# A change to a kernel

A Trainium2 kernel in raw Bass. Each change is traced through the code before it is run; then its result is given, and at the end why.

## The inputs

The reference program's inputs, by name, type and shape:

~~~text
x: float32 [4, 512, 512]
cond_2048: float32 [4, 512]
pos_BxS: int32 [4, 512]
mask_1x1xSxS_ff0: float32 [1, 1, 512, 512]
L0_cond_Wqkv: float32 [1536, 512]
L0_cond_q_bias: float32 [512]
L0_cond_v_bias: float32 [512]
L0_cond_scale_mul_log: float32 [1, 16, 1, 1]
L0_cond_Wproj: float32 [512, 512]
L0_cond_bproj: float32 [512]
L0_cond_Wada: float32 [3072, 512]
L0_cond_bada: float32 [3072]
L0_cond_Wfc1: float32 [2048, 512]
L0_cond_bfc1: float32 [2048]
L0_cond_Wfc2: float32 [512, 2048]
L0_cond_bfc2: float32 [512]
L1_cond_W_ada: float32 [1024, 512]
L1_cond_b_ada: float32 [1024]
L1_cond_Wq: float32 [512, 512]
L1_cond_Wkd: float32 [128, 512]
L1_cond_Wku: float32 [128, 128]
L1_cond_Wvu: float32 [128, 128]
L1_cond_Wo: float32 [512, 512]
L2_cond_ln1_w: float32 [512]
L2_cond_ln1_tw: float32 [512, 512]
L2_cond_ln2_w: float32 [512]
L2_cond_ln2_tw: float32 [512, 512]
L2_cond_Wq: float32 [512, 512]
L2_cond_Wk: float32 [64, 512]
L2_cond_Wv: float32 [64, 512]
L2_cond_Wo: float32 [512, 512]
L2_cond_Wg: float32 [2048, 512]
L2_cond_Wu: float32 [2048, 512]
L2_cond_Wd: float32 [512, 2048]
L3_cond_W1: float32 [8, 64, 256]
L3_cond_b1: float32 [8, 256]
L3_cond_W2: float32 [8, 256, 64]
L3_cond_b2: float32 [8, 64]
L3_cond_emb_W: float32 [512, 1024]
L3_cond_emb_b: float32 [1024]
L3_cond_ln_g: float32 [512]
L3_cond_ln_b: float32 [512]
L3_cond_out_W: float32 [512, 512]
L3_cond_out_b: float32 [512]
~~~

## The kernel

This version passes the check below. Parts that the changes do not touch are left out, as marked.

~~~python
from contextlib import ExitStack
import numpy as np
import concourse.bass as bass
from concourse import mybir
F32 = mybir.dt.float32
F32R = mybir.dt.float32r
I32 = mybir.dt.int32
ALU = mybir.AluOpType
ACT = mybir.ActivationFunctionType
AX = mybir.AxisListType
P = 128
B, T, C = 4, 512, 512
NT = T // P
NK = C // P
HID = 2048
BLK = 256
BIG = 3.0e38
(L0_SCALE1, L0_SHIFT1, L0_SCALE2, L0_SHIFT2, L1_SCALE, L1_SHIFT, L2_SCALE1, L2_SCALE2,
 L3_SCALE, L3_SHIFT) = range(10)
NMOD = 10
MOD_COND = (0, 1, 2, 3, 8, 9)
def f32(ap):
    return ap.bitcast(F32)
class Scope:
    def __init__(self, nc, ctx, tag):
        self.nc, self.ctx, self.tag, self.sems = nc, ctx, tag, []
    def sb(self, name, shape, dt=F32):
        return self.ctx.enter_context(self.nc.sbuf_tensor(f"{self.tag}_{name}", shape, dt))
    def ps(self, name, shape, dt=F32):
        return self.ctx.enter_context(self.nc.psum_tensor(f"{self.tag}_{name}", shape, dt))
    def sem(self, name):
        self.sems.append(self.ctx.enter_context(self.nc.semaphore(f"{self.tag}_{name}")))
        return self.sems[-1]
# ... lines 34 to 39 left out
def rsqrt_guess(v, y, x, a, it, magic=0x5F3759DF):
    v.tensor_scalar(it, x.bitcast(I32), 1, None, ALU.logical_shift_right)
    v.drain()
    v.tensor_scalar(y.bitcast(I32), it, -1.0, float(magic), ALU.mult, ALU.add)
    v.drain()
def rsqrt_newton(v, y, x, a, it):
    v.tensor_tensor(a, y, y, ALU.mult)
    v.drain()
    v.scalar_tensor_tensor(a, a, -0.5, x, ALU.mult, ALU.mult)
    v.drain()
    v.scalar_tensor_tensor(y, a, 1.5, y, ALU.add, ALU.mult)
# ... lines 51 to 53 left out
    for _ in range(3):
        rsqrt_newton(v, *tiles)
def passes(hi_l, lo_l, hi_r, lo_r):
# ... lines 57 to 76 stand in the diff
        small_in, x_in, silu_done, mod_mm, gam_mm = (
            S.sem(n) for n in ("small_in", "x_in", "silu_done", "mod_mm", "gam_mm"))
        mod_read = S.sem("mod_read")
        id_zero, id_done, rows_done, rows_out, tabs = (
            S.sem(n) for n in ("id_zero", "id_done", "rows_done", "rows_out", "tabs"))
# ... lines 82 to 96 stand in the diff
                sp.wait_ge(rows_done, 4)
                sp.dma_start(D["gam_rows"].rearrange("g b c -> b g c"), grow[:]).then_inc(rows_out, 16)
                sp.wait_ge(rows_out, 16)
# ... lines 100 to 103 left out
                pool.wait_ge(id_zero, 1)
                pool.affine_select(out=R.ident[:], in_=R.ident[:], compare_op=ALU.not_equal, fill=1.0,
                                   base=0, pattern=[[-1, P]], channel_multiplier=1).then_inc(id_done, 1)
# ... lines 107 to 135 stand in the diff
            def _(v):
                v.wait_ge(id_done, 1)
                v.tensor_copy(R.identr[:], R.ident[:])
# ... lines 139 to 161 stand in the diff
                    v.drain()
                    v.tensor_tensor(grow[:, 2 * i + 1], grow[:, 2 * i], brow[:, i], ALU.mult).then_inc(rows_done, 1)
        S.close()
# ... lines 165 to 167 left out
class Attn:
    def __init__(self, tag, D, NG, nk, eps, rms, scale, chunks_by_tile, masked, rope, gamma):
        self.tag, self.D, self.NG, self.nk, self.eps, self.rms = tag, D, NG, nk, eps, rms
        self.scale, self.masked, self.rope, self.gamma = scale, masked, rope, gamma
# ... lines 172 to 182 left out
def attention(nc, R, D, L, scale_g, shift_g):
    U, NG, QW, KW, SW, NO = L.U, L.NG, L.QW, L.KW, L.SW, L.NO
    QKW = QW + KW
    QKV = QW + KW + L.VW
    HD = L.D
# ... lines 188 to 190 left out
    NP = 8
# ... lines 192 to 197 left out
    is0, is1, is2 = L is L0, L is L1, L is L2
    NS = 2 if is2 else 3
    VS = 2
    VALL = P if is1 else HD
    NSH = 2 if is0 else 1
    with ExitStack() as ctx:
        S = Scope(nc, ctx, L.tag)
# ... lines 205 to 219 left out
        NR = 2 if is0 else NG
        raw = S.sb("raw", [P, NT, NR, QKW])
# ... lines 222 to 229 left out
        prob = S.sb("prob", [P, NP, T])
# ... lines 231 to 236 left out
        mod = S.sb("mod", [P, 2, NK])
        nmin = S.sb("nmin", [P, NP])
        ssum = S.sb("ssum", [P, NP])
        rinv = S.sb("rinv", [P, NP])
        stage = prob[:, 0:8].rearrange("p s t -> p (s t)").rearrange("p (r w) -> p r w", w=WCH)
        if L.masked:
            mask = S.sb("mask", [P, NT, T])
        beat = S.sb("beat", [P, NP])
        if is0:
            qb = S.sb("qb", [P, C])
            G = S.sb("G", [P, C])
            bG = S.sb("bG", [P, C])
            nrm = S.sb("nrm", [P, 4, 4 * 8])
            sq = xn[:].rearrange("p r c -> p (r c)").rearrange("p (t w) -> p t w", w=QKW)
        if L.rope:
            NTAB = NT if is1 else B * NT
            cosF = S.sb("cosF", [P, NTAB, HD])
            sinS = S.sb("sinS", [P, NTAB, HD])
            rot = S.sb("rot", [P, NT, QKW])
# ... lines 256 to 261 stand in the diff
            invf = S.sb("invf", [P, HD // 2])
            half = HD // 2
            ang = prob[:, 0, :].rearrange("p (t h) -> p t h", h=half)
            trn = prob[:, 1, :].rearrange("p (t h) -> p t h", h=half)
            red = prob[:, 2, :].rearrange("p (t h) -> p t h", h=half)
            cosr = prob[:, 3, :].rearrange("p (t h) -> p t h", h=half)
        psS = [S.ps(f"psS{i}", [P, 512]) for i in range(NS)]
        psT = [S.ps(f"psT{i}", [P, 512]) for i in range(2)]
        psO = [S.ps(f"psO{i}", [P, 512]) for i in range(NO)]
        psA = [S.ps(f"psA{i}", [P, 512]) for i in range(2)]
        w_in = [S.sem("w_in0"), S.sem("w_in1")]
        w_hi, w_lo, small_in = (S.sem(n) for n in ("w_hi", "w_lo", "small_in"))
        xn_done, lnT_done, hf_done, hT_done = (S.sem(n) for n in ("xn_done", "lnT_done", "hf_done", "hT_done"))
        proj_done, raw_done, st_done, kst_done = (S.sem(n) for n in ("proj_done", "raw_done", "st_done", "kst_done"))
        qT_mm, kT_mm, qT_done, kT_done = (S.sem(n) for n in ("qT_mm", "kT_mm", "qT_done", "kT_done"))
        s_done, min_done, exp_done, rinv_done, p_done = (
            S.sem(n) for n in ("s_done", "min_done", "exp_done", "rinv_done", "p_done"))
        pT_mm, pT_act, pT_dve, pv_done, oh_done, ol_done = (
            S.sem(n) for n in ("pT_mm", "pT_act", "pT_dve", "pv_done", "oh_done", "ol_done"))
        out_mm, out_done, g_in, xg_done = (S.sem(n) for n in ("out_mm", "out_done", "g_in", "xg_done"))
        ck_mm, ckh_done, ckl_done, tab_dve, tab_act, v_mm, v_done = (
            S.sem(n) for n in ("ck_mm", "ckh_done", "ckl_done", "tab_dve", "tab_act", "v_mm", "v_done"))
# ... lines 284 to 294 left out
        def s_bank(n):
            n = n % NTILE
            return NS - 2 if n == NTILE - 1 and NTILE % NS else n % NS
        def since(n):
            return next(d for d in range(1, NTILE) if s_bank(n - d) == s_bank(n))
        def w3(w, off, n, k):
            return w[:, off + k * n:off + (k + 1) * n]
        def jobs(n, first, more):
            hg, s = divmod(n, GS)
            todo = []
            if hg < NG:
                if is0:
                    g, x = divmod(PROJ_AT.get((hg if hg >= NG - 2 else 0, s), -1), NT)
                    if g >= 0 and (more or hg + g < NG):
                        todo.append(("proj", hg + g, x))
                if is0 and (more or hg + 1 < NG) and s in V_AT:
                    todo.append(("v", hg + 1, V_AT.index(s)))
                if not is0 and more and hg == NG - 1:
                    if 0 <= s - PROJ0 < NT:
# ... lines 314 to 319 stand in the diff
                todo.append(("ck", 0, 0))
            if not first and n in OUT_AT or n - NTILE in OUT_AT:
                todo.append(("out", 0, OUT_AT.index(n % NTILE)))
            if hg < NG and (more or hg < NG - 1):
                if not is0 and s == GS - 5:
                    todo += [("k", hg + 1, i) for i in range(L.nks)]
                if s >= GS - 4:
                    todo.append(("q", hg + 1, s - (GS - 4)))
                    if is0:
                        todo.append(("k", hg + 1, s - (GS - 4)))
            return todo
        START = ([("norm", 0, t) for t in range(NT)] + ([("ck", 0, 0)] if is1 else [])
# ... lines 332 to 334 left out
                 + ([] if is0 else [("k", 0, i) for i in range(L.nks)]))
# ... lines 336 to 343 left out
        def steps(first, more):
            before = [] if first else [((kind, hg - NG, x), i) for (kind, hg, x), i in banked(first, True, False)[-1]]
            for n, todo in enumerate(banked(first, more, not more)):
                m = n - LAG
                yield n, todo, before, None if (first and m < 0) or m > NTILE + CL else m
                before = todo
        with nc.Block() as block:
            @block.sync
            def _(sp):
                if is0:
                    sp.dma_start(mask[:], D["attn_bias"].rearrange("(t p) k -> p t k", p=P)).then_inc(small_in, 16)
                    sp.dma_start(qb[:], bcast_rows(D["q_bias"])).then_inc(small_in, 16)
                elif is1:
                    sp.dma_start(mask[:], D["sparse_mask"].rearrange("(t p) k -> p t k", p=P)).then_inc(small_in, 16)
# ... lines 358 to 362 left out
                    sp.wait_ge(tab_dve, 3)
                for i, (o, n) in enumerate(chunks):
# ... lines 365 to 370 stand in the diff
                            sp.wait_ge(out_done, NT * b)
                        sp.dma_start(G[:], bcast_rows(D["gam_rows"][0, b])).then_inc(g_in, 16)
                        sp.dma_start(bG[:], bcast_rows(D["gam_rows"][1, b])).then_inc(g_in, 16)
            @block.tensor
            def _(pe):
                freed = {0: [], 1: []}
# ... lines 377 to 381 left out
                def latent(bn, ps):
                    pe.wait_ge(hT_done, NT * (bn + 1))
                    for k in range(NK):
                        for i, (l, r) in enumerate(passes(wh, wl, hTh, hTl)):
# ... lines 386 to 417 left out
                def head_transposes(src, ps, done):
                    for t in range(NT):
                        mm = pe.transpose(ps[0:SW, t * P:(t + 1) * P].bitcast(F32R), src[:, t, :], R.identr[:])
                    mm.then_inc(done, 1)
                def out_projection(bo, t, ps):
                    pe.wait_ge(ol_done, NG * NO * (bo + 1))
                    for k in range(NK):
                        for i, (l, r) in enumerate(passes(oTh, oTl, wh, wl)):
                            mm = pe.matmul(ps[:], l[:, k, t * P:(t + 1) * P], w3(r, o_wo, C, k),
                                           start=(k == 0 and i == 0), stop=(k == NK - 1 and i == 2))
                    mm.then_inc(out_mm, 1)
                def run(job, i, b, bn, bo):
                    kind, hg, x = job
                    g = b * NG + hg
                    for w in freed[i]:
                        pe.wait_ge(*w)
# ... lines 434 to 439 stand in the diff
                    elif kind == "proj":
                        project(b, hg, x, psA[i])
                        freed[i] = [(raw_done, NRAW * (g if is0 else bn) + (x + 1))]
                    elif kind == "v":
                        project_v(hg, x, psA[i])
                        freed[i] = [(v_done, 2 * g + (x + 1))]
                    elif kind == "kv":
                        project_kv(bn, x, psA[i])
                        freed[i] = [(raw_done, NRAW * bn + (NT + x + 1))]
                    elif kind == "k":
                        if is0:
                            head_transposes(stack[:, :, x % 2, 1, :], psA[i], kT_mm)
                        else:
                            pe.wait_ge(kst_done, g + 1)
                            head_transposes(kst[:, :, x, :], psA[i], kT_mm)
# ... lines 455 to 462 left out
                def scores(b, n, first):
                    u, j = divmod(n, 4)
                    hg, qt = divmod(u, NT)
                    g = b * NG + hg
                    if qt == 0:
# ... lines 468 to 470 left out
                        elif j == 0:
                            pe.wait_ge(kT_done, L.nks * (g + 1))
                    if n >= since(n) or not first:
                        pe.wait_ge(min_done, b * NTILE + (n - since(n) + 1))
# ... lines 475 to 487 left out
                def transposes(b, m, first):
# ... lines 489 to 491 left out
                    qt = m // 4 % NT
# ... lines 493 to 496 left out
                def weigh(b, u, first):
                    hg, qt = divmod(u % U, NT)
# ... lines 499 to 539 left out
            def _(act):
                def norm_evacuate(bn, t, ps):
                    act.wait_ge(lnT_done, NT * bn + (t + 1))
                    for k in range(NK):
                        bias = R.zero[:] if is2 else mod[:, 1, k:k + 1]
                        op = act.activation(xn[:, t % XS, k * P:(k + 1) * P], ps[:, k * P:(k + 1) * P], ACT.Identity,
                                            bias=bias, scale=mod[:, 0, k:k + 1])
                    op.then_inc(hf_done, 1)
                def raw_copy(b, hg, t, ps, start):
# ... lines 549 to 556 left out
                    if is0:
                        act.activation(raw[:, t, hg % 2, :], ps[:, 0:QKW], ACT.Copy).then_inc(raw_done, 1)
                    else:
                        act.activation(raw[:, t, :, 0:QW], ps[:].rearrange("p (g w) -> p g w", w=QW), ACT.Copy,
                                       scale=0.125 if is2 else 1.0).then_inc(raw_done, 1)
                def kv_copy(b, hg, i, ps, start):
# ... lines 563 to 566 left out
                    src = ps[:, 0:4 * VALL].rearrange("p (t c) -> p t c", t=2)
# ... lines 568 to 575 left out
                    act.activation(rawv[:, tt, :], src[:, :, VALL:2 * VALL], ACT.Copy).then_inc(raw_done, 1)
# ... lines 577 to 581 left out
                def run(job, i, b, bn, start=False):
                    kind, hg, x = job
# ... lines 584 to 586 left out
                    elif kind == "ck":
                        act.wait_ge(ck_mm, bn + 1)
                        act.activation(ckh[:], psA[i][:], ACT.Copy).then_inc(ckh_done, 1)
# ... lines 590 to 598 left out
                    elif kind == "q":
                        act.wait_ge(qT_mm, 4 * g + (x + 1))
                        act.activation(qT[:, x, :], psA[i][0:SW, :], ACT.Copy).then_inc(qT_done, 1)
                def exps(b, n):
                    w = P * L.nkeys[n // 4 % NT]
                    act.wait_ge(min_done, b * NTILE + (n + 1))
                    src = prob[:, n % NP, :]
                    act.activation(prob[:, n % NP, 0:w], src[:, 0:w], ACT.Exp, bias=nmin[:, n % NP:n % NP + 1],
                                   scale=-1.0,
                                   accum_out=ssum[:, n % NP:n % NP + 1]).then_inc(exp_done, 1)
# ... lines 609 to 615 left out
                def o_copy(b, hg):
                    act.wait_ge(pv_done, b * U + (hg + 1) * NT)
                    for o in range(NO):
                        k = hg % NG * NO + o
                        bias = R.vb[:, k:k + 1] if is0 else R.zero[:]
                        act.activation(oTh[:, k, :], psO[o][:], ACT.Identity, bias=bias).then_inc(oh_done, 1)
# ... lines 622 to 642 left out
                for i, (o, n) in enumerate(chunks):
                    act.wait_ge(w_in[i % 2], 16 * (i // 2 + 1))
# ... lines 645 to 654 left out
            def _(v):
# ... lines 656 to 674 left out
                def norm_rows(b, t):
# ... lines 676 to 678 left out
                    else:
                        v.tensor_scalar(xn[:, t % XS, :], R.X[:, b * NT + t, :], mv[:, t, 0:1], rs4[:, 1, t:t + 1],
                                        ALU.subtract, ALU.mult).then_inc(xn_done, 1)
# ... lines 682 to 730 left out
                def rope_half(b, hg, i):
# ... lines 732 to 734 left out
                    to, src = slice(i * h2, (i + 1) * h2), slice((1 - i) * h2, (2 - i) * h2)
# ... lines 736 to 744 left out
                def stack_head(b, hg, j, start=False):
# ... lines 746 to 748 left out
                    if is0:
                        src = of_group(hg).rearrange("p t (s j d) -> p t s j d", s=2, d=HD)[:, :, :, j, :]
# ... lines 751 to 756 left out
                    else:
                        src = of_group(hg)[:, :, j * HD:(j + 1) * HD]
# ... lines 759 to 763 left out
                        v.tensor_tensor(part[:, :, HD:2 * HD], src, f32(part[:, :, 0:HD]),
                                        ALU.subtract).then_inc(st_done, 1)
                def stack_k(b, hg, start=False):
                    g = b * NG + hg
                    if not start:
                        v.wait_ge(kT_mm, L.nks * g)
                    src = of_group(hg)[:, :, QW:QKW]
                    hi, lo = ([(0, 0), (0, 1)], [(0, 2)]) if is1 else ([(0, 0), (1, 1)], [(0, 1), (1, 0)])
                    for i, part in hi:
                        v.tensor_copy(kst[:, :, i, part * HD:(part + 1) * HD], src)
                    v.drain()
                    for i, part in lo:
                        op = v.tensor_tensor(kst[:, :, i, part * HD:(part + 1) * HD], src,
                                             f32(kst[:, :, 0, 0:HD]), ALU.subtract)
                    op.then_inc(kst_done, 1)
# ... lines 779 to 785 stand in the diff
                        slot = x if is0 else hg % 2 * L.nks + x
                        v.wait_ge(kT_mm, L.nks * g + (x + 1))
                        v.tensor_copy(kT[:, slot, :], psA[i][0:SW, :]).then_inc(kT_done, 1)
                    elif kind == "out":
                        residual(bo, x, psA[i])
                def minima(b, n, first):
                    qt = n // 4 % NT
                    w = P * L.nkeys[qt]
# ... lines 794 to 805 stand in the diff
                    v.reciprocal(rinv[:, s0:s0 + 4], ssum[:, s0:s0 + 4]).then_inc(rinv_done, 1)
                def pT_copy(b, m, first):
                    u, j = divmod(m, 4)
                    w = P * L.nkeys[u % NT]
# ... lines 810 to 813 left out
                def o_rest(b, hg):
                    for o in range(NO):
                        k = hg % NG * NO + o
                        v.wait_ge(oh_done, b * NG * NO + (hg * NO + o + 1))
                        bias = R.vb[:, k:k + 1] if is0 else R.zero[:]
                        v.scalar_tensor_tensor(oTl[:, k, :], psO[o][:], bias, f32(oTh[:, k, :]), ALU.add,
                                               ALU.subtract).then_inc(ol_done, 1)
                def residual(bo, t, ps):
                    v.wait_ge(out_mm, NT * bo + (t + 1))
                    x = R.X[:, bo * NT + t, :]
                    if is0:
# ... lines 825 to 828 left out
                        v.tensor_tensor(x, x, xn[:, t % XS, :], ALU.add).then_inc(out_done, 1)
                    else:
                        v.tensor_tensor(x, ps[:], x, ALU.add).then_inc(out_done, 1)
                def prepare(b, s, hg):
# ... lines 833 to 844 left out
                    else:
                        first_half, second_half, cos, add = (6, 7, 8, 9) if hg == NG else (1, 3, 5, 7)
# ... lines 847 to 935 left out
            def _(pool):
                def batch(b):
                    for u in range(U):
# ... lines 939 to 948 left out
                        if is0 and u >= U - 4:
# ... lines 950 to 952 left out
                            add = pool.tensor_tensor(x, x, bG[:], ALU.add)
                            if u == U - 1:
                                add.then_inc(xg_done, 1)
# ... lines 956 to 983 left out
def mlp(nc, R, D, tag, swiglu, eps, scale_g, shift_g):
    NM = 3 if swiglu else 2
    MW = NK * BLK
    MT = BLK // P
    NBLK = HID // BLK
    BODY = 2 * B
    with ExitStack() as ctx:
        S = Scope(nc, ctx, tag)
# ... lines 992 to 1000 left out
        xn = S.sb("xn", [P, NT, C])
# ... lines 1002 to 1004 left out
        if not swiglu:
            b1c = S.sb("b1c", [P, 2 * MT])
            G = S.sb("G", [P, B, C])
# ... lines 1008 to 1013 stand in the diff
        w_in = [S.sem(f"w_in{i}") for i in range(2)]
        w_hi, w_lo, small_in, xn_done, lnT_done, hf_done, hT_done, xg_done = (
            S.sem(n) for n in ("w_hi", "w_lo", "small_in", "xn_done", "lnT_done", "hf_done", "hT_done", "xg_done"))
        up_mm, act_done, hid_done, hh_done, hl_done, y_mm, y_read, x_done = (
            S.sem(n) for n in ("up_mm", "act_done", "hid_done", "hh_done", "hl_done", "y_mm", "y_read", "x_done"))
        def mat(w, par, i, k, n):
            return w[:, par, i, k * n:(k + 1) * n]
        with nc.Block() as block:
            @block.sync
            def _(sp):
                def load(blk, par):
                    sp.dma_start(stage[:, par], D[tag + "_w"][blk]).then_inc(w_in[par], 16)
                if not swiglu:
                    sp.dma_start(b1[:], D["b1"]).then_inc(small_in, 16)
                    for b in range(B):
                        sp.dma_start(G[:, b, :], bcast_rows(D["gam_rows"][2, b])).then_inc(small_in, 16)
# ... lines 1030 to 1035 stand in the diff
                        sp.dma_start(stage[:, par], D[tag + "_w"][2 * i + (2 + par)]).then_inc(w_in[par], 16)
            @block.tensor
            def _(pe):
                def norm_transposes(b):
                    pe.wait_ge(xn_done, NT * b + NT)
                    if b > 0:
                        pe.wait_ge(hf_done, NK * b)
# ... lines 1043 to 1046 left out
                def down(s0, s):
                    par, g = divmod(s, B)
                    pe.wait_ge(hl_done, s0 * MT + MT * (s + 1))
                    for t in range(NT):
                        if s > 0:
                            pe.wait_ge(y_read, s0 * NT + (NT * (s - 1) + t + 1))
                        for m in range(MT):
                            for n, (l, r) in enumerate(passes(hidh, hidl, wh, wl)):
# ... lines 1055 to 1075 left out
                def up(s0, s):
                    par, g = divmod(s, B)
                    for m in range(MT):
                        if s > 0:
                            pe.wait_ge(hid_done if swiglu else act_done, s0 * MT + (MT * (s - 1) + m + 1))
                        for i, ps in ((0, psG), (1, psU)) if swiglu else ((0, psG),):
                            for k in range(NK):
                                for n, (l, r) in enumerate(passes(wh, wl, hTh, hTl)):
                                    mm = pe.matmul(ps[m][:], mat(l, par, i, k, BLK)[:, m * P:(m + 1) * P],
                                                   r[:, k, g * T:(g + 1) * T], start=(k == 0 and n == 0),
                                                   stop=(k == NK - 1 and n == 2))
# ... lines 1087 to 1095 stand in the diff
                    act.wait_ge(w_in[par], count)
                    act.activation(wh[:, par, m, :], stage[:, par, m, :], ACT.Copy).then_inc(w_hi, 1)
                for m in range(NM):
                    split_hi(0, m, 16)
                def norm_evacuate(b):
                    for k in range(NK):
# ... lines 1102 to 1104 left out
                        bias = R.zero[:] if swiglu else R.M[:, shift_g, k, b:b + 1]
                        scale = R.M[:, scale_g, k, b:b + 1]
                        act.activation(hTh[:, k, b * T:(b + 1) * T], psY[k][:], ACT.Identity, bias=bias, scale=scale)
                        act.activation(gate[:, k % 2, :], psY[k][:], ACT.Identity, bias=bias,
                                       scale=scale).then_inc(hf_done, 1)
                norm_evacuate(0)
                norm_evacuate(1)
                def body(i, more, first=False):
# ... lines 1113 to 1116 left out
                    for s in range(BODY):
                        par, g = divmod(s, B)
                        for m in range(MT):
                            n = MT * s + m
                            act.wait_ge(up_mm, i * (BODY * MT) + (n + 1))
                            if swiglu:
# ... lines 1123 to 1126 left out
                                act.activation(gate[:, m, :], psG[m][:], ACT.Silu).then_inc(act_done, 1)
                            else:
                                if n >= MT:
                                    act.wait_ge(hl_done, i * (BODY * MT) + (n - MT + 1))
                                act.activation(hid[:, m, :], psG[m][:], ACT.Gelu_apprx_tanh,
                                               bias=b1c[:, par * MT + m:par * MT + m + 1]
# ... lines 1133 to 1149 left out
            def _(v):
# ... lines 1151 to 1169 left out
                def norm_row(b, t):
# ... lines 1171 to 1176 left out
                    else:
                        v.tensor_scalar(xn[:, t, :], x, mv[:, n, 0:1], rs4[:, 1, n:n + 1],
                                        ALU.subtract, ALU.mult).then_inc(xn_done, 1)
# ... lines 1180 to 1194 left out
                def residual(i, s, first=False):
                    g = s % B
                    for t in range(NT):
                        v.wait_ge(y_mm, i * (BODY * NT) + (NT * s + t + 1))
                        if swiglu:
                            x = R.X[:, g * NT + t, :]
                            v.tensor_tensor(x, psY[t][:], x, ALU.add).then_inc(y_read, 1)
                        else:
# ... lines 1203 to 1206 left out
                            v.tensor_tensor(share[:, t, :], psY[t][:], G[:, g, :], ALU.mult).then_inc(y_read, 1)
                def body(i, more, first=False):
                    for s in range(BODY):
                        par, g = divmod(s, B)
                        for m in range(MT):
                            n = MT * s + m
                            v.wait_ge(act_done, i * (BODY * MT) + (n + 1))
                            if swiglu:
                                if n >= MT:
                                    v.wait_ge(hl_done, i * (BODY * MT) + (n - MT + 1))
                                v.tensor_tensor(hid[:, m, :], gate[:, m, :], psU[m][:],
                                                ALU.mult).then_inc(hid_done, 1)
# ... lines 1219 to 1228 left out
                    residual(i, BODY - 1)
                    v.drain()
                body(0, True, True)
# ... lines 1232 to 1237 stand in the diff
                    for m in range(MT):
                        pool.wait_ge(hh_done, i * (BODY * MT) + (MT * s + m + 1))
                        pool.tensor_tensor(hidl[:, s % 2, m, :], hid[:, m, :], f32(hidh[:, s % 2, m, :]),
                                           ALU.subtract).then_inc(hl_done, 1)
                if not swiglu:
                    pool.wait_ge(small_in, 16 * (1 + 2 * B))
                    for n in range(B * NT):
# ... lines 1245 to 1249 left out
                        add = pool.tensor_tensor(x, x, bG[:, n // NT, :], ALU.add)
                    add.then_inc(xg_done, 1)
                    pool.drain()
                def add_share(i, s):
                    for t in range(NT):
                        pool.wait_ge(y_read, i * (BODY * NT) + (NT * s + t + 1))
                        x = R.X[:, (s % B) * NT + t, :]
                        pool.tensor_tensor(x, x, share[:, t, :], ALU.add).then_inc(x_done, 1)
# ... lines 1258 to 1270 left out
def experts(nc, R, D):
    E, LAT, FFN = 8, 64, 256
    MT = FFN // P
# ... lines 1274 to 1277 left out
    with ExitStack() as ctx:
        S = Scope(nc, ctx, "l3")
# ... lines 1280 to 1298 left out
        mod = S.sb("mod", [P, 2, NK])
# ... lines 1300 to 1302 left out
        w_in = [S.sem(f"w_in{i}") for i in range(2)]
        w_hi, w_lo, small_in, xs_done, xT_mm, xT_done = (
            S.sem(n) for n in ("w_hi", "w_lo", "small_in", "xs_done", "xT_mm", "xT_done"))
        h_mm, h_done, hh_done, hl_pool, hl_dve, y_mm, yf_done, yf_mm, yn_done = (
            S.sem(n) for n in ("h_mm", "h_done", "hh_done", "hl_pool", "hl_dve", "y_mm", "yf_done", "yf_mm",
                               "yn_done"))
        yT_mm, z_done, zT_done, out_mm, xo_done, out_done, stored = (
            S.sem(n) for n in ("yT_mm", "z_done", "zT_done", "out_mm", "xo_done", "out_done", "stored"))
        chunks = split_chunks(WCOLS)
        with nc.Block() as block:
            @block.sync
            def _(sp):
# ... lines 1315 to 1317 left out
                for i, (o, n) in enumerate(chunks):
                    if i >= 2:
                        sp.wait_ge(w_lo, i - 1)
                    sp.dma_start(stage[:, i % 2, 0:n], D["l3_w"][:, o:o + n]).then_inc(w_in[i % 2], 16)
# ... lines 1322 to 1414 left out
            def _(act):
                turn = [0]
                for i, (o, n) in enumerate(chunks):
                    act.wait_ge(w_in[i % 2], 16 * (i // 2 + 1))
                    act.activation(wh[:, o:o + n], stage[:, i % 2, 0:n], ACT.Copy).then_inc(w_hi, 1)
                def hidden(b, e):
                    for m in range(MT):
# ... lines 1422 to 1425 left out
                        act.activation(hid[:, m, :], psH[m][:], ACT.Gelu, bias=b1[:, n:n + 1]).then_inc(h_done, 1)
                def finish(b):
                    for k in range(NK):
# ... lines 1429 to 1431 left out
                        act.activation(z[:, k % 2, :], psX[turn[0] % 2][:], ACT.Silu,
                                       bias=mod[:, 1, k:k + 1], scale=mod[:, 0, k:k + 1]).then_inc(z_done, 1)
                        turn[0] += 1
                def batch(b, first):
# ... lines 1436 to 1441 left out
                    for e in range(E):
# ... lines 1443 to 1447 left out
                        if e % 2 == 1:
                            k = e // 2
                            act.wait_ge(y_mm, b * E + (e + 1))
                            act.activation(yf[:, k, :], psY[k][:], ACT.Identity,
                                           bias=b2[:, k:k + 1]).then_inc(yf_done, 1)
# ... lines 1453 to 1459 left out
            def _(v):
# ... lines 1461 to 1483 left out
                def norm_y(b):
# ... lines 1485 to 1496 left out
                    for t in range(NT):
                        v.tensor_scalar(y[:, t, :], psY[t][:], mv[:, t, 0:1], rs4[:, 1, t:t + 1],
                                        ALU.subtract, ALU.mult).then_inc(yn_done, 1)
# ... lines 1500 to 1507 left out
                def residual(b, tiles):
                    v.wait_ge(xo_done, b + 1)
                    for t in tiles:
                        v.wait_ge(out_mm, NT * b + (t + 1))
                        x = R.X[:, bass.ds(b * NT + t, 1), :].rearrange("p o c -> p (o c)")
                        v.tensor_tensor(x, psX[turn[0] % 2][:], x, ALU.add).then_inc(out_done, 1)
# ... lines 1514 to 1541 left out
            def _(pool):
                pool.wait_ge(small_in, 48)
                with pool.Fori(0, B) as b:
                    for e in range(E):
# ... lines 1546 to 1548 left out
                        if e == 1:
                            for t in range(NT):
                                x = R.X[:, bass.ds(b * NT + t, 1), :].rearrange("p o c -> p (o c)")
                                add = pool.tensor_tensor(x, x, ob[:], ALU.add)
                            add.then_inc(xo_done, 1)
def build(nc, D):
    with ExitStack() as ctx:
        R = Scope(nc, ctx, "res")
        R.X = R.sb("X", [P, B * NT, C])
# ... lines 1558 to 1563 stand in the diff
        condition(nc, R, D)
        attention(nc, R, D, L0, L0_SCALE1, L0_SHIFT1)
        mlp(nc, R, D, "l0m", False, 1e-6, L0_SCALE2, L0_SHIFT2)
        attention(nc, R, D, L1, L1_SCALE, L1_SHIFT)
        attention(nc, R, D, L2, L2_SCALE1, None)
        mlp(nc, R, D, "l2m", True, 1e-6, L2_SCALE2, None)
# ... lines 1570 to 1581 left out
    d["wmod"] = np.stack([tiles(w) for w in (
        ada[:, 2], ada[:, 4], ada[:, 3], ada[:, 5], l1[:, 0], l1[:, 1], a["L2_cond_ln1_tw"].T,
        a["L2_cond_ln2_tw"].T, l3[:, 0], l3[:, 1], ada[:, 0], ada[:, 1])])
# ... lines 1585 to 1635 left out
    D = {k[3:]: nc.dram_tensor(k, v.shape, mybir.dt.from_np(v.dtype), kind="ExternalInput").ap()
         for k, v in arrays.items()}
# ... lines 1638 to 1642 left out
~~~

## The check

Each version is built for the chip and then run in the instruction-level simulator with its race detector on. The run must end, and the outputs must be finite and agree with the reference within bounds. A version can fail by a data race, a semaphore race, a deadlock, NaN or inf, wrong values, a read of memory that it has not written, or a refusal by the build. The simulator fills memory that was never written with NaN and refuses most reads of bytes that still belong to an earlier tile.

## Change 1, to the kernel above

~~~diff
--- before.py
+++ after.py
@@ -57,20 +57,31 @@
     return ((hi_l, hi_r), (hi_l, lo_r), (lo_l, hi_r))
 def bcast_rows(ap, n=P):
     return bass.AP(ap.tensor, ap.offset, [[0, n]] + list(ap.ap))
+def modulation_products(pe, R, g, w, ps):
+    src = R.sc if g in MOD_COND else R.cT
+    for m in range(NK):
+        for k in range(NK):
+            mm = pe.matmul(ps[:, m * B:(m + 1) * B], w[:, k, m * P:(m + 1) * P], src[:, k, :],
+                           start=(k == 0), stop=(k == NK - 1))
+    return mm
+def modulation_bias(v, R, g, ps):
+    raw = ps[:, 0:NK * B].rearrange("p (m b) -> p m b", b=B)
+    bias = R.mb[:, g, :, None].to_broadcast([P, NK, B])
+    if g in (L0_SCALE1, L0_SCALE2, L1_SCALE, L3_SCALE):
+        return v.scalar_tensor_tensor(R.M[:, g], raw, 1.0, bias, ALU.add, ALU.add)
+    if g in (L2_SCALE1, L2_SCALE2):
+        return v.scalar_tensor_tensor(R.M[:, g], raw, 1.0, bias, ALU.add, ALU.mult)
+    return v.tensor_tensor(R.M[:, g], raw, bias, ALU.add)
 def condition(nc, R, D):
     with ExitStack() as ctx:
         S = Scope(nc, ctx, "cond")
-        NW = NMOD + 2
+        NL0 = 4
+        groups = list(range(NL0)) + [NMOD, NMOD + 1]
         RING = 4
         w = S.sb("w", [P, RING, NK, C])
-        cT = S.sb("cT", [P, NK, B])
-        sc = S.sb("sc", [P, NK, B])
-        mb = S.sb("mb", [P, NMOD, NK])
-        gb = S.sb("gb", [P, 2, NK])
         arow = S.sb("arow", [B, 2, C])
         brow = S.sb("brow", [B, 2, C])
         grow = S.sb("grow", [B, 4, C])
-        tmp = S.sb("tmp", [P, NK, B])
         pm = [S.ps(f"pm{i}", [P, 512]) for i in range(2)]
         pg = [S.ps(f"pg{i}", [P, 512]) for i in range(2)]
         w_in = [S.sem(f"w_in{i}") for i in range(RING)]
@@ -82,15 +93,14 @@
         with nc.Block() as block:
             @block.sync
             def _(sp):
-                for dst, src in ((cT[:], D["condT"]), (mb[:], D["mod_b"]), (gb[:], D["l3_gb"]),
+                for dst, src in ((R.cT[:], D["condT"]), (R.mb[:], D["mod_b"]), (R.gb[:], D["l3_gb"]),
                                  (arow[:], bcast_rows(D["gam_b"], B)), (brow[:], bcast_rows(D["gam_o"], B)),
                                  (R.smB[:], bcast_rows(D["sml"])), (R.vb[:], D["v_bias"])):
                     sp.dma_start(dst, src).then_inc(small_in, 16)
-                for g in range(NW):
-                    if g >= RING:
-                        if g - RING < NMOD:
-                            sp.wait_ge(mod_mm, g - RING + 1)
-                    sp.dma_start(w[:, g % RING], D["wmod"][g]).then_inc(w_in[g % RING], 16)
+                for i, g in enumerate(groups):
+                    if i >= RING:
+                        sp.wait_ge(mod_mm, i - RING + 1)
+                    sp.dma_start(w[:, i % RING], D["wmod"][g]).then_inc(w_in[i % RING], 16)
                 for b in range(B):
                     sp.dma_start(R.X[:, NT * b:NT * b + NT, :],
                                  D["x"][b].rearrange("(t p) c -> p t c", p=P)).then_inc(x_in, 16)
@@ -107,29 +117,23 @@
             @block.scalar
             def _(act):
                 act.wait_ge(small_in, 7 * 16)
-                act.activation(sc[:], cT[:], ACT.Silu).then_inc(silu_done, 1)
+                act.activation(R.sc[:], R.cT[:], ACT.Silu).then_inc(silu_done, 1)
                 act.wait_ge(tabs, 1)
                 act.activation(R.smB[:], R.smB[:], ACT.Exp).then_inc(silu_done, 1)
                 act.wait_ge(silu_done, 2)
             @block.tensor
             def _(pe):
                 pe.wait_ge(silu_done, 1)
-                for g in range(NMOD):
-                    pe.wait_ge(w_in[g % RING], 16 * (g // RING + 1))
+                for g in range(NL0):
+                    pe.wait_ge(w_in[g], 16)
                     if g >= 2:
                         pe.wait_ge(mod_read, g - 1)
-                    src = sc if g in MOD_COND else cT
-                    for m in range(NK):
-                        for k in range(NK):
-                            mm = pe.matmul(pm[g % 2][:, m * B:(m + 1) * B],
-                                           w[:, g % RING, k, m * P:(m + 1) * P], src[:, k, :],
-                                           start=(k == 0), stop=(k == NK - 1))
-                    mm.then_inc(mod_mm, 1)
+                    modulation_products(pe, R, g, w[:, g], pm[g % 2]).then_inc(mod_mm, 1)
                 for i in range(2):
-                    g = NMOD + i
+                    g = NL0 + i
                     pe.wait_ge(w_in[g % RING], 16 * (g // RING + 1))
                     for k in range(NK):
-                        mm = pe.matmul(pg[i][0:B, :], sc[:, k, :], w[:, g % RING, k, :],
+                        mm = pe.matmul(pg[i][0:B, :], R.sc[:, k, :], w[:, g % RING, k, :],
                                        start=(k == 0), stop=(k == NK - 1))
                     mm.then_inc(gam_mm, 1)
             @block.vector
@@ -139,23 +143,9 @@
                 v.wait_ge(small_in, 7 * 16)
                 v.tensor_scalar_min(R.smB[:], R.smB[:], float(np.log(np.float32(100.0)))).then_inc(tabs, 1)
                 v.memset(R.zero[:], 0.0)
-                for g in range(NMOD):
+                for g in range(NL0):
                     v.wait_ge(mod_mm, g + 1)
-                    raw = pm[g % 2][:, 0:NK * B].rearrange("p (m b) -> p m b", b=B)
-                    bias = mb[:, g, :, None].to_broadcast([P, NK, B])
-                    if g in (L0_SCALE1, L0_SCALE2, L1_SCALE, L3_SCALE):
-                        op = v.scalar_tensor_tensor(R.M[:, g], raw, 1.0, bias, ALU.add, ALU.add)
-                    elif g in (L2_SCALE1, L2_SCALE2):
-                        op = v.scalar_tensor_tensor(R.M[:, g], raw, 1.0, bias, ALU.add, ALU.mult)
-                    else:
-                        op = v.tensor_tensor(R.M[:, g], raw, bias, ALU.add)
-                    op.then_inc(mod_read, 1)
-                v.drain()
-                v.tensor_tensor(tmp[:], R.M[:, L3_SCALE], gb[:, 1, :, None].to_broadcast([P, NK, B]), ALU.mult)
-                v.drain()
-                v.tensor_tensor(R.M[:, L3_SHIFT], R.M[:, L3_SHIFT], tmp[:], ALU.add)
-                v.tensor_tensor(R.M[:, L3_SCALE], R.M[:, L3_SCALE], gb[:, 0, :, None].to_broadcast([P, NK, B]),
-                                ALU.mult)
+                    modulation_bias(v, R, g, pm[g % 2]).then_inc(mod_read, 1)
                 for i in range(2):
                     v.wait_ge(gam_mm, i + 1)
                     v.tensor_tensor(grow[:, 2 * i], pg[i][0:B, :], arow[:, i], ALU.add).then_inc(rows_done, 1)
@@ -256,6 +246,11 @@
         if is1:
             ckh = S.sb("ckh", [P, T], F32R)
             ckl = S.sb("ckl", [P, T], F32R)
+            wmod = S.sb("wmod", [P, 3, NK, C])
+            shift = S.sb("shift", [P, NK, B])
+            wmod_in = [S.sem(f"wmod_in{i}") for i in range(3)]
+            mod_mm, mod_done = S.sem("mod_mm"), S.sem("mod_done")
+            GROUPS = (L2_SCALE1, L2_SCALE2, L3_SCALE, L3_SHIFT)
         if is2:
             pos = S.sb("pos", [P, NTAB], I32)
             posf = S.sb("posf", [P, NTAB])
@@ -314,6 +309,8 @@
                         todo.append(("proj", NG, s - PROJ0))
                     if 0 <= s - PROJ0 - NT < 2:
                         todo.append(("kv", NG, s - PROJ0 - NT))
+            if is1 and first and 5 <= n < 9:
+                todo.append(("mod", 0, n - 5))
             if more and hg == NG - 2 and s - NORM0 in NORM_T:
                 todo.append(("norm", 0, NORM_T.index(s - NORM0)))
             if more and is1 and hg == NG - 2 and s == NORM0 + NT + 2:
@@ -365,6 +362,11 @@
                     if i >= 2:
                         sp.wait_ge(w_lo, i - 1)
                     sp.dma_start(stage[:, i % 2, 0:n], D[L.tag + "_w"][:, o:o + n]).then_inc(w_in[i % 2], 16)
+                if is1:
+                    for n, g in enumerate(GROUPS):
+                        if n >= 3:
+                            sp.wait_ge(mod_mm, n - 2)
+                        sp.dma_start(wmod[:, n % 3], D["wmod"][g]).then_inc(wmod_in[n % 3], 16)
                 if is0:
                     for b in range(B):
                         if b > 0:
@@ -434,6 +436,10 @@
                     if kind == "norm":
                         norm_transposes(bn, x, psA[i])
                         freed[i] = [(hf_done, NT * bn + (x + 1))]
+                    elif kind == "mod":
+                        pe.wait_ge(wmod_in[x % 3], 16 * (x // 3 + 1))
+                        modulation_products(pe, R, GROUPS[x], wmod[:, x % 3], psA[i]).then_inc(mod_mm, 1)
+                        freed[i] = [(mod_done, x + 1)]
                     elif kind == "ck":
                         latent(bn, psA[i])
                         freed[i] = [(ckl_done, bn + 1)]
@@ -779,7 +785,17 @@
                 def run(job, i, b, bn, bo):
                     kind, hg, x = job
                     g = b * NG + hg
-                    if kind == "ck":
+                    if kind == "mod":
+                        v.wait_ge(mod_mm, x + 1)
+                        modulation_bias(v, R, GROUPS[x], psA[i]).then_inc(mod_done, 1)
+                        if GROUPS[x] == L3_SHIFT:
+                            gain, bias = (R.gb[:, n, :, None].to_broadcast([P, NK, B]) for n in range(2))
+                            v.drain()
+                            v.tensor_tensor(shift[:], R.M[:, L3_SCALE], bias, ALU.mult)
+                            v.drain()
+                            v.tensor_tensor(R.M[:, L3_SHIFT], R.M[:, L3_SHIFT], shift[:], ALU.add)
+                            v.tensor_tensor(R.M[:, L3_SCALE], R.M[:, L3_SCALE], gain, ALU.mult)
+                    elif kind == "ck":
                         v.wait_ge(ckh_done, bn + 1)
                         v.tensor_tensor(ckl[:], psA[i][:], f32(ckh[:]), ALU.subtract).then_inc(ckl_done, 1)
                     elif kind == "k":
@@ -794,12 +810,11 @@
                     v.wait_ge(s_done, b * NTILE + (n + 1))
                     if not (first and n < NP):
                         v.wait_ge(pT_mm, b * NTILE + (n - NP + 1))
-                    if True:
-                        other = mask[:, qt, 0:w] if L.masked else R.zero[:, 0:1].to_broadcast([P, w])
-                        v.memset(beat[:, n % NP:n % NP + 1], 0.0)
-                        v.tensor_tensor_reduce(prob[:, n % NP, 0:w], psS[s_bank(n)][:, 0:w], other,
-                                               -L.scale, BIG, ALU.add, ALU.min,
-                                               nmin[:, n % NP:n % NP + 1]).then_inc(min_done, 1)
+                    other = mask[:, qt, 0:w] if L.masked else R.zero[:, 0:1].to_broadcast([P, w])
+                    v.memset(beat[:, n % NP:n % NP + 1], 0.0)
+                    v.tensor_tensor_reduce(prob[:, n % NP, 0:w], psS[s_bank(n)][:, 0:w], other,
+                                           -L.scale, BIG, ALU.add, ALU.min,
+                                           nmin[:, n % NP:n % NP + 1]).then_inc(min_done, 1)
                 def inverse_sums(b, u):
                     v.wait_ge(exp_done, b * NTILE + (4 * u + 4))
                     s0 = 4 * u % NP
@@ -1008,6 +1023,9 @@
             share = S.sb("share", [P, NT, C])
             bG = share
             b1 = S.sb("b1", [P, HID // P])
+            wmod = S.sb("wmod", [P, NK, C])
+            psM = [S.ps(f"psM{i}", [P, 512]) for i in range(2)]
+            wmod_in, mod_mm = S.sem("wmod_in"), S.sem("mod_mm")
         psG = [S.ps(f"psG{i}", [P, 512]) for i in range(2)]
         psU = [S.ps(f"psU{i}", [P, 512]) for i in range(2)] if swiglu else None
         psY = [S.ps(f"psY{i}", [P, 512]) for i in range(NT)]
@@ -1030,6 +1048,10 @@
                         sp.dma_start(bG[:, b, :], bcast_rows(D["gam_rows"][3, b])).then_inc(small_in, 16)
                 load(0, 0)
                 load(1, 1)
+                if not swiglu:
+                    sp.dma_start(wmod[:], D["wmod"][L1_SCALE]).then_inc(wmod_in, 16)
+                    sp.wait_ge(mod_mm, 1)
+                    sp.dma_start(wmod[:], D["wmod"][L1_SHIFT]).then_inc(wmod_in, 16)
                 with sp.Fori(0, NBLK // 2 - 1) as i:
                     for par in range(2):
                         sp.wait_ge(w_lo, NM * 2 * i + NM * (par + 1))
@@ -1087,9 +1109,16 @@
                         mm.then_inc(up_mm, 1)
                 norm_transposes(0)
                 norm_transposes(1)
+                def modulation(n, g):
+                    pe.wait_ge(wmod_in, 16 * (n + 1))
+                    modulation_products(pe, R, g, wmod, psM[n]).then_inc(mod_mm, 1)
                 body(0, True)
+                if not swiglu:
+                    modulation(0, L1_SCALE)
                 with pe.Fori(1, NBLK // 2) as i:
                     body(i)
+                if not swiglu:
+                    modulation(1, L1_SHIFT)
             @block.scalar
             def _(act):
                 def split_hi(par, m, count):
@@ -1232,6 +1261,10 @@
                 with v.Fori(1, NBLK // 2 - 1) as i:
                     body(i, True)
                 body(NBLK // 2 - 1, False)
+                if not swiglu:
+                    for n, g in enumerate((L1_SCALE, L1_SHIFT)):
+                        v.wait_ge(mod_mm, n + 1)
+                        modulation_bias(v, R, g, psM[n])
             @block.gpsimd
             def _(pool):
                 def low(i, s):
@@ -1558,6 +1591,10 @@
         R.ident = R.sb("ident", [P, P])
         R.identr = R.sb("identr", [P, P], F32R)
         R.M = R.sb("M", [P, NMOD, NK, B])
+        R.cT = R.sb("cT", [P, NK, B])
+        R.sc = R.sb("sc", [P, NK, B])
+        R.mb = R.sb("mb", [P, NMOD, NK])
+        R.gb = R.sb("gb", [P, 2, NK])
         R.smB = R.sb("smB", [P, 16])
         R.vb = R.sb("vb", [P, NK])
         R.zero = R.sb("zero", [P, 1])
~~~

### Trace

**Step 1. Hunks in order.**
- Helpers `modulation_products` and `modulation_bias`: the PE and DVE work of one group, on a given PSUM bank.
- `condition`: groups `[0,1,2,3,10,11]` in a ring of four slots; `cT`, `sc`, `mb`, `gb` move to `R`; `tmp` and the L3 fold go.
- `attention`, L1 only: `wmod` (3·4·512·4 = 24 KiB per partition), `shift`, `wmod_in[3]`, `mod_mm`, `mod_done`; job `mod` at n = 5..8 of the first batch, in `psA[i]`.
- Sync in L1: four loads after the weight chunks. PE and DVE `run`: a `mod` branch each.
- `minima`: `if True:` removed, same instructions.
- `mlp`, non-swiglu: `wmod` (8 KiB), `psM` (two banks), `wmod_in`, `mod_mm`; two loads with a wait between them, ahead of the sync loop; two PE products, two DVE evacuations.
- `build`: four small residents, 64+64+160+32 = 320 bytes.

**Step 2. Does the ring in `condition` still match its waits?**
i = 0..3 load slots 0..3. i = 4 (group 10) waits `mod_mm >= 1` and refills slot 0; i = 5 (group 11) waits 2 and refills slot 1. PE takes groups 0..3 with `pe.wait_ge(w_in[g], 16)`. The second increment of `w_in[0]` comes only after product 0, so that wait of 16 cannot be met by it. The gamma pass has g = 4, 5: slots 0, 1 and value `16 * (4 // 4 + 1)` = 32. Banks `pm[g % 2]` are guarded by `mod_read, g - 1`. The counts agree.

**Step 3. Names and order in `condition`.**
`R.cT`, `R.mb`, `R.gb` are filled by the DMAs counted in `small_in` (7·16). `R.sc` comes from the Silu activation, and PE waits `silu_done >= 1`, which the later Exp cannot reach first because it follows on the same FIFO engine. Groups 0..3 are all in `MOD_COND`, so they read `sc`, as before. The removed drains served the L3 fold, which is gone too; the `grow` operations read `pg`, `arow`, `grow` and `brow`, not `M`.

**Step 4. L1 loads and products.**
n = 0, 1, 2 fill slots 0, 1, 2; n = 3 waits `mod_mm >= 1` and refills slot 0. PE waits for x = 0: `wmod_in[0] >= 16`; x = 3: `wmod_in[0] >= 32`. All weight chunks are issued earlier on the sync queue, so the wait at n = 3 delays no weight. The product waits for the old tenant of `psA[i]` through `freed[i]`, and sets `(mod_done, x + 1)`. Only DVE increments `mod_done`, in job order. Each m is opened and closed before the next, so a `start` clearing the bank's bits, which the Trainium skill's PSUM page states it does, harms no open sum.

**Step 5. Can the extra jobs upset the bank pairing between batches?**
`banked` is left out. Four jobs are added, an even number, only where `first` is true; `before` for a later batch uses `first` false, and n = 5..8 is not the last step. If banks alternate by a count, parity is kept. The ACT `run` shows `q` as its last branch with `exps` right after it, so `mod` falls through without reading PSUM.

**Step 6. The L3 fold on DVE.**
x = 2 writes `R.M[:, 8]`; x = 3 writes `R.M[:, 9]`, then `v.drain()`, `shift = M[8] * gb[1]`, `v.drain()`, `M[9] += shift`, `M[8] *= gb[0]`. `gain` is n = 0 and `bias` n = 1, as in the old lines. The read-after-write pairs have drains between them, and the overwrite of M[8] follows the drained read. Groups 6..9 are first needed by L2, l2m and the experts, in later blocks.

**Step 7. PSUM and space in `mlp`.**
Non-swiglu: `psM` 2 + `psG` 2 + `psY` 4 = 8 banks, exactly all, with `psU` None. The SBUF totals of L1 and l0m cannot be formed from the printed lines. `psM[n]` is written once by PE and read once after `mod_mm >= n + 1`; no bank is shared.

**Step 8. The sync queue of l0m, run by hand.**
`load(0, 0)`, `load(1, 1)`, `wmod` with L1_SCALE, then `sp.wait_ge(mod_mm, 1)`, then L1_SHIFT, and only then the loop that loads blocks 2, 3, and so on. So block 2 is not requested until `mod_mm` is 1. On PE: `body(0, True)`, then `modulation(0, L1_SCALE)`. The increment therefore needs every wait inside body 0 satisfied: blocks 0 and 1, eight steps s = 0..7.

Question: does anything in body 0 need block 2? If so, there is a cycle: block 2 → `mod_mm` → end of PE body 0 → block 2.

**Step 9. Who consumes block 2, and when.**
Before the bodies ACT splits only block 0: `split_hi(0, m, 16)`. Block 1 must then be split inside body 0, before s = 4, the first step with par = 1. By the same rotation block 2 (par 0) is split in the second half of body 0, after block 0 is done with; the `more` argument, false in the final DVE body, fits exactly that. That split waits `w_in[0] >= 32`, which block 2's DMA alone can bring.

The split lines themselves, 1133 to 1149 on ACT and 1219 to 1228 on DVE, are left out, so the exact s is not visible. The printed DVE body uses `more` nowhere, and lines 1219 to 1228 stand ahead of `residual(i, BODY - 1)`, so the DVE half of the split seems to be inside body 0 before the final residual.

**Step 10. Following the cycle.**
Suppose ACT meets the block 2 split at s = 5 or 6. ScalarE is strict FIFO, so it stops before the Gelu of s = 7. PE needs that: `down(s0, 7)` waits `hl_done` at `MT * 8` = 16, which rests on `hid` of s = 7. PE cannot end body 0, `modulation(0)` is never issued, `mod_mm` stays 0, sync stays at its wait, block 2 never comes. The same holds if DVE stops on `w_hi` before `residual(0, 6)`, since `down(0, 7)` waits for `y_read` of step 6. The cycle is avoided only if both splits come after all that PE needs of s = 7, which would leave no overlap for a double-buffered weight.

In the old order sync went straight from `load(1, 1)` to the loop, whose wait `w_lo >= NM` is met early.

**Step 11. The remainder.**
The second product needs `wmod_in >= 32`, sent after `mod_mm >= 1`, so the refill does not overwrite a live read. The DVE evacuations come last and use groups 4 and 5, which L1 reads in the next block. No fault there.

**Step 12. Weighing.**
The condition and L1 hunks hold in the printed lines. The wait in l0m's sync stream, ahead of the loads that body 0's own weight pipeline appears to need, is the one serious fault. It hits on every schedule if the hidden splits lie inside the second half of body 0. Space in L1 is a lesser doubt. The forecast is a hang.

Verdict before the run: it deadlocks (chance of passing: 21 in 100).

### Result

The version deadlocked.

~~~text
DeadlockException: Deadlock detected!
simulate(): machine quiescent with 54 timeline(s) still parked — deadlock:
  core 0 I-10513: parked on SemWait { wait: SyncWait { sync_type: semaphore, id: 156, ant_name: Some("l0m_w_in0"), wait_mode: sem_ge_imm, wait_value: Some(32), wait_reg: None }, receive_overhead_ns: 8 }
  core 0 I-10887: parked on SemWait { wait: SyncWait { sync_type: semaphore, id: 158, ant_name: Some("l0m_w_hi"), wait_mode: sem_ge_imm, wait_value: Some(5), wait_reg: None }, receive_overhead_ns: 7 }
  core 0 I-11425: parked on SemWait { wait: SyncWait { sync_type: semaphore, id: 172, ant_name: Some("l0m_y_read"), wait_mode: sem_ge_imm, wait_value: Some(17), wait_reg: None }, receive_overhead_ns: 35 }
[cut]
~~~

## Trying a fix

Steps 8 to 10 found it. `l0m_w_in0` at 32 is block 2's load; `l0m_w_hi` at 5 is its first split; `l0m_y_read` at 17 is `down(0, 5)`, t = 0. The message is cut before any `mod_mm` line. The wait must follow the block loads.

~~~diff
--- before.py
+++ after.py
@@ -1051,10 +1051,11 @@
                 if not swiglu:
                     sp.dma_start(wmod[:], D["wmod"][L1_SCALE]).then_inc(wmod_in, 16)
-                    sp.wait_ge(mod_mm, 1)
-                    sp.dma_start(wmod[:], D["wmod"][L1_SHIFT]).then_inc(wmod_in, 16)
                 with sp.Fori(0, NBLK // 2 - 1) as i:
                     for par in range(2):
                         sp.wait_ge(w_lo, NM * 2 * i + NM * (par + 1))
                         sp.dma_start(stage[:, par], D[tag + "_w"][2 * i + (2 + par)]).then_inc(w_in[par], 16)
+                if not swiglu:
+                    sp.wait_ge(mod_mm, 1)
+                    sp.dma_start(wmod[:], D["wmod"][L1_SHIFT]).then_inc(wmod_in, 16)
             @block.tensor
             def _(pe):
~~~

Block loads again depend only on `w_lo`, so body 0 can end and raise `mod_mm`. The L1_SHIFT refill still follows product 0, and `modulation(1, L1_SHIFT)` comes after every PE body, so no new cycle forms. Counts stay 16 and 32, and no space is added; the build already passed. The remaining risk is a fault in L1's `mod` jobs or its left-out bank pairing, which the hang in l0m kept from running. Chance of passing: 86 in 100.

The patched version passed the check.

The run confirms that the wait's place caused the hang; it tests no hunk alone, and the patched version was not run on a chip. The patch cures the fault and gives up only the early L1_SHIFT load. "`l0m_y_read` at 17 is `down(0, 5)`" is not certain: `add_share(0, 4)` at t = 0 waits for 17 too. "must follow" is too strong: with `modulation(0, L1_SCALE)` ahead of `body(0, True)` on PE, the wait could stay where it was.

## Why change 1 failed

The deciding rule, from code and message: a wait in the sync queue holds back every load behind it, so the increment it waits for may not depend on any of those loads. Before the change nothing stood between `load(1, 1)` and the loop, whose waits are on `w_lo` alone. A chip (not run) would hang too: the Trainium skill's page on debugging hangs lists an unsatisfiable set of semaphore waits as a cause.

The trace in hindsight. Steps 8 to 10 decided it, and what they say of the order of the queue holds.

Steps 9 and 10 rested on left-out split lines and guessed their place. The result narrows that doubt: `y_read` stayed below 17, so PE cannot pass `down(0, 5)`, earlier than the `down(0, 7)` of the supposed case. Step 5 rested on the left-out `banked`; the patched version passed with the L1 jobs unchanged, which also settles the L1 space doubt of step 12 for the build and the simulator. No second fault showed.

To carry over. When a wait is put into a queue ahead of other loads, check whether the work that raises the awaited semaphore itself needs a load behind that wait, directly or through another engine, counting any use of a prefetched load that stands before that increment.
